# A change to a kernel

A Trainium2 kernel in Tile. Each change is traced through the code before it is run; then its result is given, and at the end why.

## The inputs

From the reference program:

~~~python
kernel_name = 'mk_prb_d2_jaxref_r8_4517a7'
~~~

The reference program's inputs, by name, type and shape:

~~~text
L0_attn_h: float32 [16, 256, 128]
L0_attn_Wqvk: float32 [128, 384]
L0_attn_Wo: float32 [128, 128]
L0_ffn_router_w: float32 [8, 128]
L0_ffn_router_b: float32 [8]
L0_ffn_W: float32 [8, 128, 256]
L0_ffn_V: float32 [8, 128, 256]
L0_ffn_W_out: float32 [8, 256, 128]
L1_attn_Wq: float32 [8, 16, 16]
L1_attn_Wk: float32 [8, 16, 16]
L1_attn_Wv: float32 [8, 16, 16]
L1_attn_W1: float32 [128, 128]
L1_attn_W2: float32 [128, 128]
L1_attn_gn_w: float32 [128]
L1_attn_gn_b: float32 [128]
L1_ffn_Wr: float32 [128, 8]
L1_ffn_br: float32 [8]
L1_ffn_W1: float32 [8, 128, 512]
L1_ffn_b1: float32 [8, 512]
L1_ffn_W2: float32 [8, 512, 128]
L1_ffn_b2: float32 [8, 128]
~~~

## The kernel

This version passes the check below. Parts that the changes do not touch are left out, as marked.

~~~python
import math
from contextlib import ExitStack, nullcontext
import numpy as np
import concourse.bass as bass
import concourse.tile as tile
from concourse import mybir
from concourse.masks import make_identity
from concourse._compat import with_exitstack
F32 = mybir.dt.float32
BF16 = mybir.dt.bfloat16
I32 = mybir.dt.int32
AF = mybir.ActivationFunctionType
ALU = mybir.AluOpType
AX = mybir.AxisListType
PSUM = bass.MemoryType.PSUM
DRAM = bass.MemoryType.DRAM
P = 128
EPS = 1e-5
NEG = -1.0e30
H0 = 16
E = 8
CAP = 256
NSLOT = E * CAP
DH = 256
H1 = 8
FF = 512
NFC = FF // P
TOP_P = 0.8
# ... lines 29 to 54 left out
):
    nc = tc.nc
    B, S, D = h.shape
    N = B * S
    NT = N // P
    NBLK = NT // 4
# ... lines 61 to 63 left out
    const = ctx.enter_context(tc.tile_pool(name="const", bufs=1))
    xpool = ctx.enter_context(tc.tile_pool(name="xpool", bufs=1))
    w1pool = ctx.enter_context(tc.tile_pool(name="w1pool", bufs=1))
    dram = ctx.enter_context(tc.tile_pool(name="dram", bufs=1, space=DRAM))
    def bc(ap, shape):
        return ap.to_broadcast(list(shape))
    def tt(o, a, b, op, eng=None):
        (eng or nc.vector).tensor_tensor(o, a, b, op)
    x = xpool.tile([P, NT, D], F32)
    wqvk_sb = w1pool.tile([P, 3 * D], F32)
# ... lines 74 to 77 left out
    ident = const.tile([P, P], F32)
    make_identity(nc, ident)
    ident_bf = const.tile([P, P], BF16)
    nc.vector.tensor_copy(ident_bf, ident)
    ones = const.tile([P, P], F32)
    nc.vector.memset(ones, 1.0)
    before = const.tile([P, P], F32)
    nc.gpsimd.affine_select(
        out=before, in_=ones, compare_op=ALU.is_gt, fill=0.0, base=0, pattern=[[1, P]], channel_multiplier=-1
    )
    cmask = const.tile([P, 4, P], BF16)
    nc.vector.memset(cmask, 0.0)
    nc.gpsimd.affine_select(
        out=cmask, in_=cmask, compare_op=ALU.is_ge, fill=NEG, base=0, pattern=[[0, 4], [-1, P]], channel_multiplier=1
    )
    hm16 = const.tile([P, 2], F32)
    nc.vector.tensor_reduce(hm16, ident.rearrange("p (g j r) -> p j g r", g=4, j=2), AX.XY, ALU.add)
    blk16 = const.tile([P, H1], F32)
    nc.vector.tensor_reduce(blk16, ident.rearrange("p (h r) -> p h r", h=H1), AX.X, ALU.add)
    lower = const.tile([P, E, E], BF16)
    lower_eq = const.tile([P, E, E], BF16)
    for m, cmp in ((lower, ALU.is_gt), (lower_eq, ALU.is_ge)):
        nc.vector.memset(m, 1.0)
        nc.gpsimd.affine_select(
            out=m, in_=m, compare_op=cmp, fill=0.0, base=0, pattern=[[1, E], [-1, E]], channel_multiplier=0
        )
    ebase = const.tile([P, E], F32)
    nc.gpsimd.iota(ebase, pattern=[[CAP, E]], base=0, channel_multiplier=0, allow_small_or_imprecise_dtypes=True)
    carry = const.tile([P, E, NT], F32)
    nc.vector.memset(carry, 1.0)
    nc.vector.memset(carry[:, :, 0:1], 0.0)
    WR = D + 2
    xbufs = [dram.tile([NSLOT, WR], F32, name=f"xbuf{k}") for k in range(2)]
    ybuf = dram.tile([NSLOT + 1, D], F32)
    big = ctx.enter_context(tc.tile_pool(name="big", bufs=1))
    wk = ctx.enter_context(tc.tile_pool(name="wk", bufs=2))
    ps = ctx.enter_context(tc.tile_pool(name="ps", bufs=8, space=PSUM))
    def bank(shape, name="sc"):
        return ps.tile(shape, F32, tag="sc", name=name)
    chain = {"on": False, "last": None}
    def pe(ins):
        if chain["on"] and chain["last"] is not None:
            tc.add_manual_dep(
                ins.ins,
                chain["last"].name,
                mybir.DependencyInfo(mybir.DependencyClass.NoSync, mybir.DependencyReason.DATA),
                reason="order",
            )
        chain["last"] = ins.ins
        return ins
    def matmul(*args, **kw):
        return pe(nc.tensor.matmul(*args, **kw))
    def transpose(*args):
        return pe(nc.tensor.transpose(*args))
    xnw = big.tile([P, NT, WR], F32, tag="xnw")
    xnT = big.tile([P, N], F32)
    def ln_stats(mv, t, k):
        st = wk.tile([P, 6], F32, tag="lnst", bufs=4, name="st")
        nc.vector.bn_stats(st, x[:, t, :])
        nc.vector.bn_aggr(mv[:, k, :], st)
    def rsqrt_of(o, var):
        nc.vector.tensor_scalar(o, var, EPS, None, ALU.add)
        nc.scalar.activation(o, o, AF.Sqrt)
        nc.vector.reciprocal(o, o)
    def normalize(o, t, mv, rstd, k):
        nc.vector.tensor_scalar(o, x[:, t, :], mv[:, k, 0:1], rstd[:, k : k + 1], ALU.subtract, ALU.mult)
    mv0 = big.tile([P, NT, 2], F32)
    rstd0 = big.tile([P, NT], F32)
    def transpose0(i):
        pT = bank([P, 4, P], "pT")
        for k in range(4):
            t = 4 * i + k
            normalize(xnw[:, t, 0:D], t, mv0, rstd0, t)
            transpose(pT[:, k, :], xnw[:, t, 0:D], ident)
        nc.scalar.copy(xnT[:, 512 * i : 512 * i + 512], pT.rearrange("p k n -> p (k n)"))
    wqk = w1pool.tile([P, 2, 2, P], F32)
    nc.gpsimd.memset(wqk, 0.0)
    r32 = w1pool.tile([P, 32], F32)
    nc.vector.tensor_reduce(r32, ident.rearrange("p (j r) -> p r j", j=4), AX.X, ALU.add)
    km = w1pool.tile([P, 2], F32)
    nc.vector.tensor_reduce(km, r32[:, 0:16].rearrange("p (a r) -> p a r", a=2), AX.X, ALU.add)
    qm = w1pool.tile([P, 2], F32)
    nc.vector.tensor_scalar(qm, km, 1.0 / math.sqrt(D), None, ALU.mult)
    kone = r32[:, 16:17]
    spread = w1pool.tile([H0, H0, 8], F32)
    nc.vector.tensor_copy(spread, bc(ident[0:H0, 0:H0].unsqueeze(2), [H0, H0, 8]))
    for t in range(8):
        ln_stats(mv0, t, t)
# ... lines 166 to 174 left out
    wo_sb = w1pool.tile([P, D], F32)
# ... lines 176 to 180 left out
    rw_sb = w1pool.tile([E, D], F32)
    nc.sync.dma_start(rw_sb, router_w)
    rb_sb = w1pool.tile([P, E], F32)
    nc.sync.dma_start(rb_sb, router_b.partition_broadcast(P))
    zeros = wk.tile([P, 8 * WR], F32, tag="pt0", name="zeros")
    nc.gpsimd.memset(zeros, 0.0)
    for xbuf in xbufs:
        for q in range(2):
            half = xbuf[q * NSLOT // 2 : (q + 1) * NSLOT // 2, :]
            nc.sync.dma_start(half.rearrange("(p r) d -> p (r d)", p=P), zeros)
    nc.sync.dma_start(ybuf[NSLOT : NSLOT + 1, :], zeros[0:1, 0:D])
    WV_sb = big.tile([P, 2, E, DH], F32, tag="WV")
    nc.sync.dma_start(WV_sb[:, 0], W.rearrange("e d f -> d e f"))
    nc.sync.dma_start(WV_sb[:, 1], V.rearrange("e d f -> d e f"))
    Wout_sb = big.tile([P, E, DH // P, D], F32)
    nc.sync.dma_start(Wout_sb, W_out.rearrange("e (c p) d -> p e c d", p=P))
    wst = w1pool.tile([P, 3, 16], F32)
    for i, wsrc in enumerate((Wq, Wk, Wv)):
        nc.sync.dma_start(wst[:, i, :], wsrc.rearrange("h d e -> (h d) e"))
    rW1_sb = w1pool.tile([P, D], F32)
    nc.sync.dma_start(rW1_sb, rW1)
    rW2_sb = w1pool.tile([P, D], F32)
    nc.sync.dma_start(rW2_sb, rW2)
    gnw_sb = w1pool.tile([P, 1], F32)
    nc.sync.dma_start(gnw_sb, gn_w.unsqueeze(1))
    gnb_sb = w1pool.tile([P, 1], F32)
    nc.sync.dma_start(gnb_sb, gn_b.unsqueeze(1))
    wr_sb = w1pool.tile([P, E], F32)
    nc.sync.dma_start(wr_sb, Wr)
    br_sb = w1pool.tile([P, E], F32)
    nc.sync.dma_start(br_sb, br.partition_broadcast(P))
    b1_sb = w1pool.tile([E * NFC, P], F32)
    nc.sync.dma_start(b1_sb, fb1.rearrange("e (c p) -> (e c) p", p=P))
    b2_sb = w1pool.tile([E, D], F32)
    nc.sync.dma_start(b2_sb, fb2)
    def project(n):
        cols = slice(S * n, S * n + S)
        kU = wk.tile([P, 2, S], F32, tag="kU", name="kU")
        qM = wk.tile([P, 2, 2, S], F32, tag="qM", name="qM")
        pq = bank([P, 2, S], "pq")
        pk = bank([P, 2, S], "pk")
        for m, o in ((0, pq), (1, pk)):
            for s in range(2):
                matmul(o[:, s, :], lhsT=wqk[:, m, s, :], rhs=xnT[:, cols], start=True, stop=True)
        for a in range(2):
            nc.scalar.activation(qM[:, :, a, :], pq, AF.Copy, scale=qm[:, a : a + 1])
        nc.vector.tensor_scalar(kU, pk, kone, None, ALU.add)
        pv = bank([P, 2, P], "pv")
        for t in range(2):
# ... lines 230 to 236 left out
        va = wk.tile([P, 2, 8, 32], F32, tag="va", bufs=3, name="va")
        va4 = va.rearrange("p k h (d a) -> p (k h) d a", a=4)
        nc.gpsimd.memset(va4[:, :, :, 2:4], 1.0)
        nc.vector.tensor_copy(va4[:, :, :, 0:2], pv.rearrange("p k (h a d) -> p (k h) d a", a=2, d=8))
        return kU, qM, va
    def top(ops, u, js, nm):
        kU, qM, _ = ops
        banks = {j: bank([P, 512], "top") for j in js}
        todo = {j: [] for j in js}
        for j in js:
            r = slice(32 * j, 32 * j + 32)
            if u == 0:
                matmul(banks[j], lhsT=ident_bf, rhs=cmask.rearrange("p j k -> p (j k)"), start=True, stop=True)
# ... lines 250 to 253 left out
            else:
# ... lines 255 to 257 left out
                for a in range(2):
                    todo[j].append((out[:, a], qM[r, s, a, P:S], kU[r, s, :], False, S))
        def after():
            for j in js:
                if u == 0:
                    o = nm[:, 0].rearrange("p (h j) -> p h j", j=4)[:, :, j]
                    i = banks[j].rearrange("p (a k) -> p a k", k=P)
                else:
                    o = nm[:, 1].rearrange("p (h j) -> p h j", j=4)[:, 2 * u - 2 : 2 * u, j]
                    i = banks[j].rearrange("p (a k) -> p a k", a=2)
                nc.vector.tensor_reduce(o, i, AX.X, ALU.max, negate=True)
        return todo, after
    def top_rows(ops, nm):
        qM = ops[1]
        pm = bank([16, S], "pm")
        for c in range(2):
            transpose(pm[:, c * P : c * P + P], nm[:, c, :], ident)
        mT = wk.tile([16, S], F32, tag="mT", name="mT")
        nc.vector.tensor_copy(mT, pm)
        for s in range(2):
            for a in range(2):
                h0 = 8 * s + 4 * a
                nc.sync.dma_start(qM[16:P:32, s, a, :], mT[h0 : h0 + 4, :])
    def weights(ops, u, js, pts):
        kU, qM, _ = ops
        if u not in pts:
            pts[u] = wk.tile([P, 4, 512], F32, tag="pt1" if u == 0 else "pt0", bufs=1 if u == 0 else 2, name="pt")
# ... lines 285 to 287 left out
        for j in js:
# ... lines 289 to 293 left out
            else:
                s = u - 1
                todo[j].append((banks[j], kU[r, s, 0:P], qM[r, s].rearrange("p a k -> p (a k)"), True, 2 * S))
        def after():
            for j in js:
                nc.scalar.activation(pt[:, j, :], banks[j], AF.Exp)
            diag = pt[:, js[0] : js[0] + 2, :]
            if u == 0:
                diag, m = diag.rearrange("p j (a q) -> p (j a) q", q=P), 8
            else:
                diag, m = diag.rearrange("p j (a q) -> p (j a) q", q=S)[:, :, 0:P], 4
            return nc.gpsimd.affine_select(
                out=diag,
                in_=diag,
                compare_op=ALU.is_ge,
                fill=0.0,
                base=0,
                pattern=[[0, m], [1, P]],
                channel_multiplier=-1,
            )
        return todo, after
    def together(*parts):
        todo = {}
        for t, _ in parts:
            todo.update(t)
        sent = dict.fromkeys(todo, 0)
        while any(todo.values()):
            j = min((k for k in todo if todo[k]), key=lambda k: sent[k])
            out, lhsT, rhs, start, n = todo[j].pop(0)
            matmul(out, lhsT=lhsT, rhs=rhs, start=start, stop=True, skip_group_check=True)
            sent[j] += n
        return [after() for _, after in parts]
    def values(ops, s, pts, num, dd):
        va = ops[2]
        av = bank([P, 2, S], "av")
        for j in range(4):
            matmul(
# ... lines 331 to 333 left out
                start=True,
                stop=False,
            )
        for j in range(4):
            matmul(
                av[32 * j : 32 * j + 32, :, P:S],
                lhsT=va[:, 1, 4 * s + j, :],
                rhs=pts[0][:, j, 256 * s : 256 * s + 256].rearrange("p (a q) -> p a q", a=2),
                start=False,
                stop=True,
            )
        sv = wk.tile([P, 2, S], F32, tag="sv", name="sv")
        nc.scalar.copy(sv, av)
        nc.sync.dma_start(dd[8 * s : 8 * s + 8, :].rearrange("(a j) q -> j a q", a=2), sv[2:P:32, :, :])
        for a in range(2):
            r = slice(64 * s + 32 * a, 64 * s + 32 * a + 32)
            nc.sync.dma_start(num[r, :], sv[a:P:4, a, :])
    def denominators(dd):
        dc = wk.tile([P, 32], F32, tag="dc", name="dc")
        nc.sync.dma_start(dc, dd.rearrange("r (c q) -> (r c) q", q=32))
        dr = wk.tile([P, 32], F32, tag="dr", name="dr")
        nc.vector.reciprocal(dr, dc)
        di = dram.tile([H0, S], F32, tag="di", bufs=3, name="di")
        nc.sync.dma_start(di.rearrange("r (c q) -> (r c) q", q=32), dr)
        den = wk.tile([H0, S], F32, tag="den", name="den")
        nc.sync.dma_start(den, di)
        return den
    def divide(num, den):
        pd = bank([P, S], "pd")
        matmul(pd, lhsT=spread.rearrange("r g d -> r (g d)"), rhs=den, start=True, stop=True)
        wv = wk.tile([P, S], F32, tag="wv", name="wv")
        tt(wv, num, pd, ALU.mult)
        return wv
    def project_out(n, wv):
        po = bank([P, 2, P], "po")
        for c in range(2):
            matmul(po[:, c, :], lhsT=wv[:, c * P : c * P + P], rhs=wo_sb, start=True, stop=True)
        t = 2 * n
        tt(x[:, t : t + 2, :], po, x[:, t : t + 2, :], ALU.add)
    idx = big.tile([P, 2, NT], I32)
    def pairwise(v, tie, nt, tags):
        vj = bc(v.unsqueeze(2), [P, nt, E, E])
        vi = bc(v.unsqueeze(3), [P, nt, E, E])
        g = wk.tile([P, nt, E, E], BF16, tag=tags[0], name="pw_g")
        q = wk.tile([P, nt, E * E], BF16, tag=tags[1], name="pw_q")
        q4 = q.rearrange("p t (i j) -> p t i j", i=E)
        tt(g, vj, vi, ALU.is_gt)
        tt(q4, vj, vi, ALU.is_equal)
        tt(q, q, bc(tie.rearrange("p i j -> p (i j)").unsqueeze(1), [P, nt, E * E]), ALU.mult)
        tt(g, g, q4, ALU.add)
        return g
    def route():
        rwT = w1pool.tile([P, E], F32)
        prw = bank([P, 512], "prw")
        transpose(prw[:, 0:E], rw_sb, ident[0:E, 0:E])
        nc.vector.tensor_copy(rwT, prw[:, 0:E])
        plog = bank([P, NT, E], "plog")
        for t in range(NT):
            matmul(plog[:, t, :], lhsT=xnT[:, t * P : t * P + P], rhs=rwT, start=True, stop=True)
        ra = wk.tile([P, 4, NT, E], F32, tag="qTm", name="ra")
        rb = wk.tile([P, 4, NT, E], F32, tag="qTm", name="rb")
        lg, rank, asg, pr = (ra[:, k] for k in range(4))
        pos, slot, oh = (rb[:, k] for k in range(3))
        tt(lg, plog, bc(rb_sb.unsqueeze(1), [P, NT, E]), ALU.add)
        yield
        g = pairwise(lg, lower, NT, ("s", "s"))
        yield
        nc.vector.tensor_reduce(rank, g, AX.X, ALU.add)
        nc.vector.tensor_scalar(asg, rank, 1.5, None, ALU.is_lt)
        for _ in range(4):
            yield
        pcnt = bank([P, 2, NT * E], "pcnt")
        asg_f = asg.rearrange("p t e -> p (t e)")
        matmul(pcnt[:, 0, :], lhsT=before, rhs=asg_f, start=True, stop=True)
        matmul(pcnt[:, 1, :], lhsT=ones, rhs=asg_f, start=True, stop=True)
        tot = wk.tile([P, E, NT], F32, tag="qs", name="tot")
        nc.vector.tensor_copy(tot, pcnt[:, 1, :].rearrange("p (t e) -> p e t", e=E))
        run = wk.tile([P, E, NT], F32, tag="qs", name="run")
        nc.vector.tensor_tensor_scan(
            run.rearrange("p e t -> p (e t)"),
            carry.rearrange("p e t -> p (e t)"),
            tot.rearrange("p e t -> p (e t)"),
            0.0,
            ALU.mult,
            ALU.add,
        )
        tt(run, run, tot, ALU.subtract)
        tt(pos, pcnt[:, 0, :].rearrange("p (t e) -> p t e", e=E), run.rearrange("p e t -> p t e"), ALU.add)
        tt(slot, pos, bc(ebase.unsqueeze(1), [P, NT, E]), ALU.add)
        yield
        val = wk.tile([P, 2, NT], F32, tag="rt", bufs=6, name="val")
        kept = wk.tile([P, 2, NT], F32, tag="rt", bufs=6, name="kept")
        for k in range(2):
            nc.vector.tensor_scalar(oh, rank, float(k), None, ALU.is_equal)
            pk = wk.tile([P, NT], F32, tag="pk", name="pk")
            sk = wk.tile([P, NT], F32, tag="sk", name="sk")
            for o, src in ((pk, pos), (sk, slot), (val[:, k, :], lg)):
                tt(pr, oh, src, ALU.mult)
                nc.vector.tensor_reduce(o, pr, AX.X, ALU.add)
            nc.vector.tensor_scalar(kept[:, k, :], pk, CAP - 0.5, None, ALU.is_lt)
            nc.vector.scalar_tensor_tensor(sk, sk, float(-NSLOT), kept[:, k, :], ALU.add, ALU.mult)
            nc.vector.tensor_scalar(idx[:, k, :], sk, float(NSLOT), None, ALU.add)
            yield
        ed = wk.tile([P, NT], F32, tag="rt", bufs=6, name="ed")
        tt(ed, val[:, 1, :], val[:, 0, :], ALU.subtract)
        nc.scalar.activation(ed, ed, AF.Exp)
        w0 = wk.tile([P, NT], F32, tag="rt", bufs=6, name="w0")
        nc.vector.tensor_scalar(w0, ed, 1.0, None, ALU.add)
        nc.vector.reciprocal(w0, w0)
        tt(ed, ed, w0, ALU.mult)
        for k, w in ((0, w0), (1, ed)):
            tt(xnw[:, :, D + k], w, kept[:, k, :], ALU.mult)
    def scatter(t, k):
        nc.gpsimd.indirect_dma_start(
            out=xbufs[k],
            out_offset=bass.IndirectOffsetOnAxis(ap=idx[:, k, t : t + 1], axis=0),
            in_=xnw[:, t, :],
            in_offset=None,
            bounds_check=NSLOT - 1,
            oob_is_err=False,
        )
    held = {}
    def expert_a(e):
        xk = wk.tile([P, 2, 2, WR], F32, tag="qTm", name="xk")
        for k in range(2):
            nc.sync.dma_start(xk[:, k], xbufs[k][e * CAP : (e + 1) * CAP, :].rearrange("(c p) d -> p c d", p=P))
        xs = wk.tile([P, 2, D], F32, tag="qs", name="xs")
        tt(xs, xk[:, 0, :, 0:D], xk[:, 1, :, 0:D], ALU.add)
        ws = wk.tile([P, 2], F32, tag="ws", bufs=4, name="ws")
        tt(ws, xk[:, 0, :, D], xk[:, 1, :, D + 1], ALU.add)
        pxs = bank([P, CAP], "pxs")
        for c in range(2):
            transpose(pxs[:, c * P : c * P + P], xs[:, c, :], ident)
        xsT = wk.tile([P, CAP], F32, tag="sq", name="xsT")
        nc.vector.tensor_copy(xsT, pxs)
        held[e] = [ws, xsT]
    def expert_b(e):
        xsT = held[e].pop()
        pb = bank([P, 2, CAP], "pb")
        pa = bank([P, 2, CAP], "pa")
        for o, w in ((pb, 1), (pa, 0)):
            for f in range(2):
                matmul(o[:, f, :], lhsT=WV_sb[:, w, e, f * P : f * P + P], rhs=xsT, start=True, stop=True)
        sb = wk.tile([P, 2, CAP], F32, tag="kT", name="sb")
        nc.scalar.activation(sb, pb, AF.Silu)
        hT = wk.tile([P, 2, CAP], F32, tag="s", name="ehT")
        tt(hT, pa, sb, ALU.mult)
        held[e].append(hT)
    def expert_c(e):
        ws, hT = held.pop(e)
        py = bank([P, 2, D], "py")
        for c in range(2):
            for f in range(2):
                matmul(
                    py[:, c, :],
                    lhsT=hT[:, f, c * P : c * P + P],
                    rhs=Wout_sb[:, e, f, :],
                    start=(f == 0),
                    stop=(f == 1),
                )
        ys = wk.tile([P, 2, D], F32, tag="rg", name="ys")
        for c in range(2):
            nc.scalar.activation(ys[:, c, :], py[:, c, :], AF.Copy, scale=ws[:, c : c + 1])
        nc.sync.dma_start(ybuf[e * CAP : (e + 1) * CAP, :].rearrange("(c p) d -> p c d", p=P), ys)
    def experts():
        for e in range(E + 2):
            if 0 <= e - 2:
                expert_c(e - 2)
            if 0 <= e - 1 < E:
                expert_b(e - 1)
            if e < E:
                expert_a(e)
            yield
    def combine(t, k):
        nc.gpsimd.indirect_dma_start(
            out=x[:, t, :],
            out_offset=None,
            in_=ybuf,
            in_offset=bass.IndirectOffsetOnAxis(ap=idx[:, k, t : t + 1], axis=0),
            compute_op=ALU.add,
        )
    lin = np.linspace(np.log(1.0 / 512.0), np.log(1.0 / 32.0), H1)
    gammas = (1.0 - np.exp(lin)).astype(np.float32)
    lng = [float(np.log(np.float64(g))) for g in gammas]
    decay = w1pool.tile([P, H1, P], F32)
    kdec = w1pool.tile([P, H1], F32)
    qdec = w1pool.tile([P, P], F32)
    wqk1 = w1pool.tile([P, 2, H1, 16], F32)
    wtok = w1pool.tile([P, 2 * D + E], F32)
    avg = w1pool.tile([P, H1], F32)
    b1T = w1pool.tile([P, E * NFC], F32)
    vms = [w1pool.tile([P, 2, 4, 4, 16], F32, name=f"vm{k}") for k in range(3)]
    prob = big.tile([P, NT, E], F32)
    gate = big.tile([P, NT, E], F32)
    retd = [dram.tile([P, 512], F32, name=f"retd{i}") for i in range(NBLK)]
    gstd = [dram.tile([H1, 512], F32, name=f"gstd{i}") for i in range(NBLK)]
    def prepare1():
        dist = wk.tile([P, P], F32, tag="ks", name="dist")
        nc.gpsimd.iota(dist, pattern=[[1, P]], base=0, channel_multiplier=-1, allow_small_or_imprecise_dtypes=True)
        for hd in range(H1):
            nc.scalar.activation(decay[:, hd, :], dist, AF.Exp, scale=lng[hd])
        nc.gpsimd.affine_select(
            out=decay,
            in_=decay,
            compare_op=ALU.is_ge,
            fill=0.0,
            base=0,
            pattern=[[0, H1], [1, P]],
            channel_multiplier=-1,
        )
        back = w1pool.tile([P, 1], F32)
        nc.gpsimd.iota(
            back, pattern=[[0, 1]], base=P - 1, channel_multiplier=-1, allow_small_or_imprecise_dtypes=True
        )
        lrow = w1pool.tile([P, H1], F32)
        for hd in range(H1):
            nc.gpsimd.memset(lrow[:, hd : hd + 1], lng[hd])
        nc.scalar.activation(kdec, lrow, AF.Exp, scale=back)
        tt(lrow, lrow, blk16, ALU.mult)
        lcol = w1pool.tile([P, 1], F32)
        nc.vector.tensor_reduce(lcol, lrow, AX.X, ALU.add)
        ahead = wk.tile([P, P], F32, tag="st", name="ahead")
        nc.gpsimd.iota(ahead, pattern=[[1, P]], base=1, channel_multiplier=0, allow_small_or_imprecise_dtypes=True)
        nc.scalar.activation(qdec, ahead, AF.Exp, scale=lcol)
        vmean = w1pool.tile([P, 1], F32)
        nc.vector.tensor_reduce(vmean, wst[:, 2, :], AX.X, ALU.add)
        nc.vector.tensor_scalar(vmean, vmean, 1.0 / 16.0, None, ALU.mult)
        nc.vector.tensor_scalar(wst[:, 2, :], wst[:, 2, :], vmean, None, ALU.subtract)
        for o, i in ((wqk1[:, 0], 0), (wqk1[:, 1], 1), (wtok[:, 0:D], 2), (wtok[:, D + E : 2 * D + E], 1)):
            if i == 2 or o.shape[1] != H1:
                o = o.rearrange("p (h e) -> p h e", h=H1)
            tt(
                o,
                bc(wst[:, i, :].unsqueeze(1), [P, H1, 16]),
                bc(blk16.unsqueeze(2), [P, H1, 16]),
                ALU.mult,
            )
        nc.vector.tensor_copy(wtok[:, D : D + E], wr_sb)
        nc.vector.tensor_scalar(avg, blk16, 1.0 / 16.0, None, ALU.mult)
        pb1 = bank([P, E * NFC], "pb1")
        transpose(pb1, b1_sb, ident[0 : E * NFC, 0 : E * NFC])
        nc.vector.tensor_copy(b1T, pb1)
        for vm in vms:
            nc.gpsimd.memset(vm, 0.0)
    def norm1(i):
        mv = wk.tile([P, 4, 2], F32, tag="mv1", name="mv1")
        for k in range(4):
            ln_stats(mv, 4 * i + k, k)
        rstd = wk.tile([P, 4], F32, tag="rstd1", name="rstd1")
        rsqrt_of(rstd, mv[:, :, 1])
        xn1 = wk.tile([P, 4, D], F32, tag="xn1", bufs=1, name="xn1")
        for k in range(4):
            normalize(xn1[:, k, :], 4 * i + k, mv, rstd, k)
        return xn1
    def transpose1(i, xn1):
        pT = bank([P, 4, P], "pT")
        for k in range(4):
            transpose(pT[:, k, :], xn1[:, k, :], ident)
        nc.scalar.copy(xnT[:, 512 * i : 512 * i + 512], pT.rearrange("p k n -> p (k n)"))
    def retention_in(i):
# ... lines 594 to 596 left out
        qTm = wk.tile([P, 2, 512], F32, tag="qTm", name="qTm")
        nc.scalar.activation(qTm[:, 0, :], pq, AF.Copy, scale=hm16[:, 0:1])
        nc.scalar.activation(qTm[:, 1, :], pq, AF.Copy, scale=hm16[:, 1:2])
        qs = wk.tile([P, 2, P], F32, tag="qs", name="qs")
        tt(qs, pq.rearrange("p (b c n) -> p b c n", b=2, c=2)[:, :, 1], bc(qdec.unsqueeze(1), [P, 2, P]), ALU.mult)
        pk = bank([P, 512], "pk1")
        matmul(pk, lhsT=wqk1[:, 1].rearrange("p h e -> p (h e)"), rhs=xnT[:, cols], start=True, stop=True)
        kT = wk.tile([P, 512], F32, tag="kT", name="kT")
        nc.scalar.copy(kT, pk)
        return qTm, qs, kT
    def scores1(n, ops1):
        qTm, _, kT = ops1
        b0 = (n % 2) * S
        s = wk.tile([P, 4, 2, 2, P], F32, tag="s", name="s")
# ... lines 611 to 623 left out
    def tokens(n):
# ... lines 625 to 630 left out
        ks = wk.tile([P, H1, 16], F32, tag="ks", name="ks")
# ... lines 632 to 641 left out
    def state(tok):
        vm, ks = tok
        pst = bank([P, 4, 2, 16], "pst")
        matmul(
            pst, lhsT=ks.rearrange("p h d -> p (h d)"), rhs=vm[:, 0, :, 0:4:3, :], start=True, stop=True
        )
        st = wk.tile([P, H1, 16], F32, tag="st", name="st1")
        tt(st, pst.rearrange("p j a e -> p (j a) e"), bc(blk16.unsqueeze(2), [P, H1, 16]), ALU.mult)
        return vm, st
    def retained(n, ops1, s, tok, rg):
        _, qs, _ = ops1
# ... lines 653 to 673 left out
        half = slice((n % 2) * S, (n % 2) * S + S)
        sq = wk.tile([P, S], F32, tag="sq", name="sq")
        nc.scalar.activation(sq, pret, AF.Square)
        nc.scalar.copy(rg[:, half], pret)
        return sq
    def variance(n, sq, pvar):
        matmul(pvar[:, (n % 2) * S : (n % 2) * S + S], lhsT=avg, rhs=sq, start=True, stop=True)
    def group_std(i, rg, pvar):
        nc.sync.dma_start(retd[i], rg)
        v8 = wk.tile([H1, 512], F32, tag="v8", bufs=1, name="v8")
        nc.scalar.copy(v8, pvar)
        dv = dram.tile([H1, 512], F32, tag="dv", bufs=2, name="dv")
        nc.sync.dma_start(dv, v8)
        vc = wk.tile([P, 32], F32, tag="vc", name="vc")
        nc.sync.dma_start(vc, dv.rearrange("r (c q) -> (r c) q", q=32))
        rsqrt_of(vc, vc)
        nc.sync.dma_start(gstd[i].rearrange("r (c q) -> (r c) q", q=32), vc)
    def gates(i):
        p = prob[:, 4 * i : 4 * i + 4, :]
        red = wk.tile([P, 4], F32, tag="red", name="red")
        nc.vector.tensor_reduce(red, p, AX.X, ALU.max)
        tt(p, p, bc(red.unsqueeze(2), [P, 4, E]), ALU.subtract)
        nc.scalar.activation(p, p, AF.Exp)
        nc.vector.tensor_reduce(red, p, AX.X, ALU.add)
        nc.vector.reciprocal(red, red)
        tt(p, p, bc(red.unsqueeze(2), [P, 4, E]), ALU.mult)
        g = pairwise(p, lower_eq, 4, ("pw_g", "pw_q"))
        cnt = wk.tile([P, 4, E], F32, tag="cnt", name="cnt")
        nc.vector.tensor_reduce(cnt, g, AX.X, ALU.add)
        gp = wk.tile([P, 4, E, E], F32, tag="gp", bufs=1, name="gp")
        tt(gp, g, bc(p.unsqueeze(2), [P, 4, E, E]), ALU.mult)
        cum = wk.tile([P, 4, E], F32, tag="cum", name="cum")
        nc.vector.tensor_reduce(cum, gp, AX.X, ALU.add)
        nc.vector.tensor_scalar(cum, cum, TOP_P, None, ALU.is_lt)
        nc.vector.tensor_scalar(cnt, cnt, 1.5, None, ALU.is_lt)
        tt(cum, cum, cnt, ALU.max)
        tt(gate[:, 4 * i : 4 * i + 4, :], p, cum, ALU.mult)
    def layer1(i):
        xn1 = norm1(i)
        yield
        transpose1(i, xn1)
        yield
        ops1 = retention_in(i)
        rg = wk.tile([P, 512], F32, tag="rg", name="rg")
        yield
        s0 = scores1(2 * i, ops1)
        tok0 = tokens(2 * i)
        yield
        tok0 = state(tok0)
        tok1 = tokens(2 * i + 1)
        yield
        s1 = scores1(2 * i + 1, ops1)
        tok1 = state(tok1)
        yield
        sq0 = retained(2 * i, ops1, s0, tok0, rg)
        yield
        sq1 = retained(2 * i + 1, ops1, s1, tok1, rg)
        pvar = bank([H1, 512], "pvar")
        variance(2 * i, sq0, pvar)
        yield
        gates(i)
        variance(2 * i + 1, sq1, pvar)
        group_std(i, rg, pvar)
    def norms0():
        for t in range(8, NT):
            ln_stats(mv0, t, t)
            if t % 8 == 7:
                yield
        rsqrt_of(rstd0[:, 8:NT], mv0[:, 8:NT, 1])
        for i in range(2, NBLK):
            transpose0(i)
            yield
    def scatters():
        for t in range(NT):
            for k in range(2):
                scatter(t, k)
            yield
    def combines(i):
        for k in range(2):
            for t in range(4 * i, 4 * i + 4, 2):
                combine(t, k)
                combine(t + 1, k)
                yield
    def one(f):
        f()
        yield
    def load1():
        for q in range(4):
            es = slice(2 * q, 2 * q + 2)
            nc.sync.dma_start(fW1_sb[:, es, :], fW1[es].rearrange("e d f -> d e f"))
            nc.sync.dma_start(fW2_sb[:, es, :, :], fW2[es].rearrange("e (c p) d -> p e c d", p=P))
    NF = 8
    def after(portion, *gens):
        return [portion, [g for g in gens]]
    beside = [
        after(0, norms0(), route(), scatters()),
        after(7 * NF - 2, experts(), one(prepare1)),
    ]
    beside += [after((8 + i) * NF, combines(i)) for i in range(NBLK)]
    beside += [after((8 + i) * NF + 7, layer1(i)) for i in range(NBLK - 1)]
    at = {"portion": 0}
    def fill(select=None):
        with tc.issue_after(select.ins) if select is not None else nullcontext():
            for start, gens in beside:
                while gens and start <= at["portion"]:
                    try:
                        next(gens[0])
                        break
                    except StopIteration:
                        gens.pop(0)
        at["portion"] += 1
    ops = {}
# ... lines 786 to 788 left out
    for n in range(B):
        maxima[n] = None
    maxima[0] = wk.tile([P, 2, 16], F32, tag="nm", name="nm")
    for u in range(3):
        together(top(ops[0], u, (0, 1), maxima[0]), top(ops[0], u, (2, 3), maxima[0]))
    top_rows(ops[0], maxima[0])
    chain["on"] = True
    chain["last"] = None
    prev = None
    fW1_sb = fW2_sb = None
    for n in range(B):
        pts = {}
        num = wk.tile([P, S], F32, tag="num", name="num")
        dd = dram.tile([H0, S], F32, tag="dd", bufs=3, name="dd")
        if n + 1 < B:
            maxima[n + 1] = wk.tile([P, 2, 16], F32, tag="nm", name="nm")
# ... lines 805 to 813 left out
        if n + 1 < B:
            top_rows(ops[n + 1], maxima[n + 1])
        if prev is not None:
            wv = divide(*prev)
        values(ops[n], 1, pts, num, dd)
        fill()
        if prev is not None:
            project_out(n - 1, wv)
        prev = num, denominators(dd)
        fill()
        if n == 8:
            fW1_sb = big.tile([P, E, FF], F32, tag="WV", name="fW1_sb")
            fW2_sb = big.tile([P, E, NFC, D], F32, tag="xnw", name="fW2_sb")
            load1()
    chain["on"] = False
    for _, gens in beside:
        for g in gens:
            for _ in g:
                pass
    project_out(B - 1, divide(*prev))
    for _ in layer1(NBLK - 1):
        pass
    for i in range(NBLK):
        cols = slice(512 * i, 512 * i + 512)
        xb = x[:, 4 * i : 4 * i + 4, :]
        rb = wk.tile([P, 512], F32, tag="rg", name="rb")
        nc.sync.dma_start(rb, retd[i])
        gs = wk.tile([P, 512], F32, tag="va", bufs=3, name="gs")
# ... lines 842 to 845 left out
        si = wk.tile([P, 512], F32, tag="kT", name="si")
        nc.scalar.activation(si, pg, AF.Silu)
        rT = wk.tile([P, 512], F32, tag="kU", name="rT")
# ... lines 849 to 853 left out
        gT = wk.tile([E, 4, P], F32, tag="sv", name="gT")
# ... lines 855 to 860 left out
        for e in range(E):
            hT = wk.tile([P, NFC, 512], F32, tag="pt0", name="hT")
# ... lines 863 to 886 left out
_INS = [
# ... lines 888 to 909 left out
_OUTS = [((16, 256, 128), "float32")]
def kernel(**inputs):
# ... lines 912 to 915 left out
    for name in _INS:
        a = np.ascontiguousarray(inputs[name])
        arrays[f"in_{name}_dram"] = a
        args.append(
            nc.dram_tensor(f"in_{name}_dram", a.shape, mybir.dt.from_np(a.dtype), kind="ExternalInput").ap()
        )
    for i, (shape, dtype) in enumerate(_OUTS):
        dt = mybir.dt.from_np(np.dtype(dtype))
        args.append(nc.dram_tensor(f"out_{i}_dram", shape, dt, kind="ExternalOutput").ap())
# ... lines 925 to 930 left out
~~~

## The check

Each version is built for the chip and then run in the instruction-level simulator with its race detector on. The run must end, and the outputs must be finite and agree with the reference within bounds. A version can fail by a data race, a semaphore race, a deadlock, NaN or inf, wrong values, a read of memory that it has not written, or a refusal by the build. The simulator fills memory that was never written with NaN and refuses most reads of bytes that still belong to an earlier tile. Tile gives a tile its slot at its first write; tiles of one tag take their slots in the order in which the code first writes them, while other ready work may be reordered; a deadlock over slots is found when the kernel is built.

## Change 1, to the kernel above

~~~diff
--- before.py
+++ after.py
@@ -20,7 +20,7 @@
 H0 = 16
 E = 8
 CAP = 256
-NSLOT = E * CAP
+NCH = CAP // 128
 DH = 256
 H1 = 8
 FF = 512
@@ -101,14 +101,27 @@
         nc.gpsimd.affine_select(
             out=m, in_=m, compare_op=cmp, fill=0.0, base=0, pattern=[[1, E], [-1, E]], channel_multiplier=0
         )
-    ebase = const.tile([P, E], F32)
-    nc.gpsimd.iota(ebase, pattern=[[CAP, E]], base=0, channel_multiplier=0, allow_small_or_imprecise_dtypes=True)
+    eid = const.tile([P, E], F32)
+    nc.gpsimd.iota(eid, pattern=[[1, E]], base=0, channel_multiplier=0, allow_small_or_imprecise_dtypes=True)
+    slots = const.tile([P, CAP], F32)
+    nc.gpsimd.iota(slots, pattern=[[1, CAP]], base=0, channel_multiplier=0, allow_small_or_imprecise_dtypes=True)
+    slotc = const.tile([P, NCH], F32)
+    nc.gpsimd.iota(slotc, pattern=[[P, NCH]], base=0, channel_multiplier=1, allow_small_or_imprecise_dtypes=True)
+    tile0 = const.tile([P, 1], F32)
+    for j in range(4):
+        nc.gpsimd.iota(
+            tile0[32 * j : 32 * j + 32],
+            pattern=[[0, 1]],
+            base=0,
+            channel_multiplier=P,
+            allow_small_or_imprecise_dtypes=True,
+        )
     carry = const.tile([P, E, NT], F32)
     nc.vector.memset(carry, 1.0)
     nc.vector.memset(carry[:, :, 0:1], 0.0)
-    WR = D + 2
-    xbufs = [dram.tile([NSLOT, WR], F32, name=f"xbuf{k}") for k in range(2)]
-    ybuf = dram.tile([NSLOT + 1, D], F32)
+    WR = D + E + 1
+    xtab = dram.tile([N + 1, WR], F32)
+    ytab = dram.tile([2 * (N + 1), D], F32)
     big = ctx.enter_context(tc.tile_pool(name="big", bufs=1))
     wk = ctx.enter_context(tc.tile_pool(name="wk", bufs=2))
     ps = ctx.enter_context(tc.tile_pool(name="ps", bufs=8, space=PSUM))
@@ -182,13 +195,13 @@
     nc.sync.dma_start(rw_sb, router_w)
     rb_sb = w1pool.tile([P, E], F32)
     nc.sync.dma_start(rb_sb, router_b.partition_broadcast(P))
-    zeros = wk.tile([P, 8 * WR], F32, tag="pt0", name="zeros")
+    zeros = wk.tile([P, 8 * D], F32, tag="pt0", name="zeros")
     nc.gpsimd.memset(zeros, 0.0)
-    for xbuf in xbufs:
-        for q in range(2):
-            half = xbuf[q * NSLOT // 2 : (q + 1) * NSLOT // 2, :]
-            nc.sync.dma_start(half.rearrange("(p r) d -> p (r d)", p=P), zeros)
-    nc.sync.dma_start(ybuf[NSLOT : NSLOT + 1, :], zeros[0:1, 0:D])
+    nc.sync.dma_start(xtab[N : N + 1, :], zeros[0:1, 0:WR])
+    for k in range(2):
+        for q in range(4):
+            r = k * (N + 1) + q * N // 4
+            nc.sync.dma_start(ytab[r : r + N // 4, :].rearrange("(p r) d -> p (r d)", p=P), zeros)
     WV_sb = big.tile([P, 2, E, DH], F32, tag="WV")
     nc.sync.dma_start(WV_sb[:, 0], W.rearrange("e d f -> d e f"))
     nc.sync.dma_start(WV_sb[:, 1], V.rearrange("e d f -> d e f"))
@@ -370,7 +383,8 @@
             matmul(po[:, c, :], lhsT=wv[:, c * P : c * P + P], rhs=wo_sb, start=True, stop=True)
         t = 2 * n
         tt(x[:, t : t + 2, :], po, x[:, t : t + 2, :], ALU.add)
-    idx = big.tile([P, 2, NT], I32)
+    idx = big.tile([P, E, NCH], I32)
+    idx_f = big.tile([P, E, NCH], F32)
     def pairwise(v, tie, nt, tags):
         vj = bc(v.unsqueeze(2), [P, nt, E, E])
         vi = bc(v.unsqueeze(3), [P, nt, E, E])
@@ -392,81 +406,137 @@
             matmul(plog[:, t, :], lhsT=xnT[:, t * P : t * P + P], rhs=rwT, start=True, stop=True)
         ra = wk.tile([P, 4, NT, E], F32, tag="qTm", name="ra")
         rb = wk.tile([P, 4, NT, E], F32, tag="qTm", name="rb")
-        lg, rank, asg, pr = (ra[:, k] for k in range(4))
-        pos, slot, oh = (rb[:, k] for k in range(3))
+        lg, rank, first, second = (ra[:, k] for k in range(4))
+        pr = rb[:, 0]
+        asg = rb[:, 1].rearrange("p t e -> p (t e)").rearrange("p (e t) -> p e t", e=E)
         tt(lg, plog, bc(rb_sb.unsqueeze(1), [P, NT, E]), ALU.add)
         yield
         g = pairwise(lg, lower, NT, ("s", "s"))
         yield
         nc.vector.tensor_reduce(rank, g, AX.X, ALU.add)
-        nc.vector.tensor_scalar(asg, rank, 1.5, None, ALU.is_lt)
-        for _ in range(4):
-            yield
-        pcnt = bank([P, 2, NT * E], "pcnt")
-        asg_f = asg.rearrange("p t e -> p (t e)")
-        matmul(pcnt[:, 0, :], lhsT=before, rhs=asg_f, start=True, stop=True)
-        matmul(pcnt[:, 1, :], lhsT=ones, rhs=asg_f, start=True, stop=True)
-        tot = wk.tile([P, E, NT], F32, tag="qs", name="tot")
-        nc.vector.tensor_copy(tot, pcnt[:, 1, :].rearrange("p (t e) -> p e t", e=E))
-        run = wk.tile([P, E, NT], F32, tag="qs", name="run")
-        nc.vector.tensor_tensor_scan(
-            run.rearrange("p e t -> p (e t)"),
-            carry.rearrange("p e t -> p (e t)"),
-            tot.rearrange("p e t -> p (e t)"),
-            0.0,
-            ALU.mult,
-            ALU.add,
-        )
-        tt(run, run, tot, ALU.subtract)
-        tt(pos, pcnt[:, 0, :].rearrange("p (t e) -> p t e", e=E), run.rearrange("p e t -> p t e"), ALU.add)
-        tt(slot, pos, bc(ebase.unsqueeze(1), [P, NT, E]), ALU.add)
-        yield
-        val = wk.tile([P, 2, NT], F32, tag="rt", bufs=6, name="val")
-        kept = wk.tile([P, 2, NT], F32, tag="rt", bufs=6, name="kept")
-        for k in range(2):
-            nc.vector.tensor_scalar(oh, rank, float(k), None, ALU.is_equal)
-            pk = wk.tile([P, NT], F32, tag="pk", name="pk")
-            sk = wk.tile([P, NT], F32, tag="sk", name="sk")
-            for o, src in ((pk, pos), (sk, slot), (val[:, k, :], lg)):
-                tt(pr, oh, src, ALU.mult)
-                nc.vector.tensor_reduce(o, pr, AX.X, ALU.add)
-            nc.vector.tensor_scalar(kept[:, k, :], pk, CAP - 0.5, None, ALU.is_lt)
-            nc.vector.scalar_tensor_tensor(sk, sk, float(-NSLOT), kept[:, k, :], ALU.add, ALU.mult)
-            nc.vector.tensor_scalar(idx[:, k, :], sk, float(NSLOT), None, ALU.add)
-            yield
-        ed = wk.tile([P, NT], F32, tag="rt", bufs=6, name="ed")
+        nc.vector.tensor_scalar(asg.rearrange("p e t -> p t e"), rank, 1.5, None, ALU.is_lt)
+        yield
+        yield from search(asg)
+        val = wk.tile([P, 2, NT], F32, tag="rt", bufs=3, name="val")
+        nc.vector.tensor_scalar(first, rank, 0.0, None, ALU.is_equal)
+        nc.vector.tensor_scalar(second, rank, 1.0, None, ALU.is_equal)
+        nc.vector.tensor_reduce(val[:, 0, :], lg, AX.X, ALU.max)
+        tt(pr, second, lg, ALU.mult)
+        nc.vector.tensor_reduce(val[:, 1, :], pr, AX.X, ALU.add)
+        tt(pr, second, bc(eid.unsqueeze(1), [P, NT, E]), ALU.mult)
+        nc.vector.tensor_reduce(xnw[:, :, D + E], pr, AX.X, ALU.add)
+        ed = wk.tile([P, NT], F32, tag="rt", bufs=3, name="ed")
         tt(ed, val[:, 1, :], val[:, 0, :], ALU.subtract)
         nc.scalar.activation(ed, ed, AF.Exp)
-        w0 = wk.tile([P, NT], F32, tag="rt", bufs=6, name="w0")
+        yield
+        w0 = wk.tile([P, NT], F32, tag="rt", bufs=3, name="w0")
         nc.vector.tensor_scalar(w0, ed, 1.0, None, ALU.add)
         nc.vector.reciprocal(w0, w0)
         tt(ed, ed, w0, ALU.mult)
-        for k, w in ((0, w0), (1, ed)):
-            tt(xnw[:, :, D + k], w, kept[:, k, :], ALU.mult)
-    def scatter(t, k):
-        nc.gpsimd.indirect_dma_start(
-            out=xbufs[k],
-            out_offset=bass.IndirectOffsetOnAxis(ap=idx[:, k, t : t + 1], axis=0),
-            in_=xnw[:, t, :],
-            in_offset=None,
-            bounds_check=NSLOT - 1,
-            oob_is_err=False,
-        )
+        tt(first, first, bc(w0.unsqueeze(2), [P, NT, E]), ALU.mult)
+        tt(second, second, bc(ed.unsqueeze(2), [P, NT, E]), ALU.mult)
+        tt(xnw[:, :, D : D + E], first, second, ALU.add)
+        table = xtab[0:N, :].rearrange("(t p) d -> p t d", p=P)
+        for q in range(8):
+            ts = slice(4 * q, 4 * q + 4)
+            nc.sync.dma_start(table[:, ts, :], xnw[:, ts, :])
+        yield
+    def search(asg):
+        pcnt = bank([P, 2, E * NT], "pcnt")
+        asg_f = asg.rearrange("p e t -> p (e t)")
+        matmul(pcnt[:, 0, :], lhsT=before, rhs=asg_f, start=True, stop=True)
+        matmul(pcnt[:, 1, :], lhsT=ones, rhs=asg_f, start=True, stop=True)
+        tot = wk.tile([P, E * NT], F32, tag="qs", name="tot")
+        nc.vector.tensor_copy(tot, pcnt[:, 1, :])
+        run = wk.tile([P, E, NT], F32, tag="s", name="run")
+        run_f = run.rearrange("p e t -> p (e t)")
+        nc.vector.tensor_tensor_scan(run_f, carry.rearrange("p e t -> p (e t)"), tot, 0.0, ALU.mult, ALU.add)
+        tt(tot, run_f, tot, ALU.subtract)
+        come = wk.tile([P, E * NT], F32, tag="qs", name="come")
+        tt(come, pcnt[:, 0, :], tot, ALU.add)
+        tt(come, come, asg_f, ALU.add)
+        yield
+        pcT = bank([P, 512], "pcT")
+        for h in range(2):
+            transpose(pcT[:, h * P : h * P + P], come[:, h * P : h * P + P], ident)
+            matmul(
+                pcT[:, 2 * P + h : 2 * P + h + 1],
+                lhsT=tot[0:1, h * P : h * P + P],
+                rhs=ones[0:1, 0:1],
+                start=True,
+                stop=True,
+                skip_group_check=True,
+            )
+        by = wk.tile([P, 2, P], F32, tag="sq", name="by")
+        nc.vector.tensor_copy(by, pcT[:, 0 : 2 * P].rearrange("p (h k) -> p h k", h=2))
+        lim = wk.tile([P, 4], F32, tag="lim", bufs=1, name="lim")
+        nc.vector.tensor_copy(lim[:, 0:2], pcT[:, 2 * P : 2 * P + 2])
+        nc.vector.tensor_copy(lim[:, 2:4], by[:, :, P - 1])
+        within = wk.tile([P, 2, CAP], F32, tag="kT", name="within")
+        for h in range(2):
+            nc.vector.tensor_scalar(within[:, h, :], slots, lim[:, h : h + 1], None, ALU.is_ge)
+            nc.vector.scalar_tensor_tensor(
+                within[:, h, :], slots, lim[:, 2 + h : 3 + h], within[:, h, :], ALU.is_lt, ALU.mult
+            )
+        for h in range(2):
+            nc.vector.tensor_copy(by[:, h, P - 1 : P], tile0)
+        yield
+        leq = wk.tile([P, 2 * NCH, P - 1], BF16, tag="rg", name="leq")
+        for e2 in range(0, E, 2):
+            pw = bank([P, 2, NCH, P], "pw")
+            for k in range(2):
+                r = slice(32 * ((e2 + k) % 4), 32 * ((e2 + k) % 4) + 32)
+                for c in range(NCH):
+                    matmul(
+                        pw[:, k, c, :],
+                        lhsT=within[r, (e2 + k) // 4, c * P : c * P + P],
+                        rhs=by[r, (e2 + k) // 4, :],
+                        start=True,
+                        stop=True,
+                    )
+            pw4 = pw.rearrange("p k c n -> p (k c) n")
+            for k in range(2):
+                tt(
+                    leq[:, k * NCH : k * NCH + NCH, :],
+                    pw[:, k, :, 0 : P - 1],
+                    bc(slotc.unsqueeze(2), [P, NCH, P - 1]),
+                    ALU.is_le,
+                )
+            o = idx_f[:, e2 : e2 + 2, :].rearrange("p k c -> p (k c)")
+            nc.vector.tensor_reduce(o, leq, AX.X, ALU.add)
+            tt(o, o, pw4[:, :, P - 1], ALU.add)
+            if e2 % 4 == 2:
+                yield
+        void = wk.tile([P, E, NCH], F32, tag="void", bufs=1, name="void")
+        tt(void, bc(slotc.unsqueeze(1), [P, E, NCH]), bc(run[:, :, NT - 1 : NT], [P, E, NCH]), ALU.is_ge)
+        nc.vector.scalar_tensor_tensor(idx_f, void, float(N - (P - 1)), idx_f, ALU.mult, ALU.add)
+        nc.vector.tensor_copy(idx, idx_f)
+        yield
     held = {}
+    def gather(e):
+        xk = wk.tile([P, NCH, WR], F32, tag="qTm", name="xk")
+        for c in range(NCH):
+            nc.gpsimd.indirect_dma_start(
+                out=xk[:, c, :],
+                out_offset=None,
+                in_=xtab,
+                in_offset=bass.IndirectOffsetOnAxis(ap=idx[:, e, c : c + 1], axis=0),
+            )
+        held[e] = [xk]
     def expert_a(e):
-        xk = wk.tile([P, 2, 2, WR], F32, tag="qTm", name="xk")
-        for k in range(2):
-            nc.sync.dma_start(xk[:, k], xbufs[k][e * CAP : (e + 1) * CAP, :].rearrange("(c p) d -> p c d", p=P))
-        xs = wk.tile([P, 2, D], F32, tag="qs", name="xs")
-        tt(xs, xk[:, 0, :, 0:D], xk[:, 1, :, 0:D], ALU.add)
-        ws = wk.tile([P, 2], F32, tag="ws", bufs=4, name="ws")
-        tt(ws, xk[:, 0, :, D], xk[:, 1, :, D + 1], ALU.add)
+        xk = held[e].pop()
+        ws = wk.tile([P, NCH], F32, tag="ws", bufs=4, name="ws")
+        nc.vector.tensor_copy(ws, xk[:, :, D + e])
+        to = wk.tile([P, NCH], I32, tag="to", bufs=4, name="to")
+        snd = wk.tile([P, NCH], F32, tag="snd", bufs=2, name="snd")
+        nc.vector.tensor_scalar(snd, xk[:, :, D + E], float(e), float(N + 1), ALU.is_equal, ALU.mult)
+        tt(to, snd, idx_f[:, e, :], ALU.add)
         pxs = bank([P, CAP], "pxs")
-        for c in range(2):
-            transpose(pxs[:, c * P : c * P + P], xs[:, c, :], ident)
+        for c in range(NCH):
+            transpose(pxs[:, c * P : c * P + P], xk[:, c, 0:D], ident)
         xsT = wk.tile([P, CAP], F32, tag="sq", name="xsT")
         nc.vector.tensor_copy(xsT, pxs)
-        held[e] = [ws, xsT]
+        held[e] = [to, ws, xsT]
     def expert_b(e):
         xsT = held[e].pop()
         pb = bank([P, 2, CAP], "pb")
@@ -480,7 +550,7 @@
         tt(hT, pa, sb, ALU.mult)
         held[e].append(hT)
     def expert_c(e):
-        ws, hT = held.pop(e)
+        to, ws, hT = held.pop(e)
         py = bank([P, 2, D], "py")
         for c in range(2):
             for f in range(2):
@@ -494,24 +564,35 @@
         ys = wk.tile([P, 2, D], F32, tag="rg", name="ys")
         for c in range(2):
             nc.scalar.activation(ys[:, c, :], py[:, c, :], AF.Copy, scale=ws[:, c : c + 1])
-        nc.sync.dma_start(ybuf[e * CAP : (e + 1) * CAP, :].rearrange("(c p) d -> p c d", p=P), ys)
+        for c in range(NCH):
+            nc.gpsimd.indirect_dma_start(
+                out=ytab,
+                out_offset=bass.IndirectOffsetOnAxis(ap=to[:, c : c + 1], axis=0),
+                in_=ys[:, c, :],
+                in_offset=None,
+            )
     def experts():
-        for e in range(E + 2):
-            if 0 <= e - 2:
-                expert_c(e - 2)
+        for e in range(E + 3):
+            if 0 <= e - 3:
+                expert_c(e - 3)
+            if 0 <= e - 2 < E:
+                expert_b(e - 2)
             if 0 <= e - 1 < E:
-                expert_b(e - 1)
+                expert_a(e - 1)
             if e < E:
-                expert_a(e)
+                gather(e)
             yield
-    def combine(t, k):
-        nc.gpsimd.indirect_dma_start(
-            out=x[:, t, :],
-            out_offset=None,
-            in_=ybuf,
-            in_offset=bass.IndirectOffsetOnAxis(ap=idx[:, k, t : t + 1], axis=0),
-            compute_op=ALU.add,
-        )
+    def combine(i):
+        for k in range(2):
+            r = k * (N + 1) + 512 * i
+            ym = wk.tile([P, 4, D], F32, tag="ym", name="ym")
+            nc.sync.dma_start(ym, ytab[r : r + 512, :].rearrange("(t p) d -> p t d", p=P))
+            held["y", i, k] = ym
+        yield
+        yield
+        for k in range(2):
+            tt(x[:, 4 * i : 4 * i + 4, :], x[:, 4 * i : 4 * i + 4, :], held.pop(("y", i, k)), ALU.add)
+            yield
     lin = np.linspace(np.log(1.0 / 512.0), np.log(1.0 / 32.0), H1)
     gammas = (1.0 - np.exp(lin)).astype(np.float32)
     lng = [float(np.log(np.float64(g))) for g in gammas]
@@ -743,17 +824,6 @@
         for i in range(2, NBLK):
             transpose0(i)
             yield
-    def scatters():
-        for t in range(NT):
-            for k in range(2):
-                scatter(t, k)
-            yield
-    def combines(i):
-        for k in range(2):
-            for t in range(4 * i, 4 * i + 4, 2):
-                combine(t, k)
-                combine(t + 1, k)
-                yield
     def one(f):
         f()
         yield
@@ -766,10 +836,10 @@
     def after(portion, *gens):
         return [portion, [g for g in gens]]
     beside = [
-        after(0, norms0(), route(), scatters()),
-        after(7 * NF - 2, experts(), one(prepare1)),
+        after(0, norms0(), route()),
+        after(4 * NF, experts(), one(prepare1)),
     ]
-    beside += [after((8 + i) * NF, combines(i)) for i in range(NBLK)]
+    beside += [after((8 + i) * NF, combine(i)) for i in range(NBLK)]
     beside += [after((8 + i) * NF + 7, layer1(i)) for i in range(NBLK - 1)]
     at = {"portion": 0}
     def fill(select=None):
~~~

### Trace

1. Hunks in order.
   - Constants: `NSLOT` goes, and `NCH = CAP // 128` = 2 comes.
   - Setup: `eid`, `slots`, `slotc` and `tile0` replace `ebase`. `WR` goes from 130 to 137. DRAM `xtab` [4097,137] and `ytab` [8194,128] replace the old buffers.
   - Zero fill: `zeros` [P,1024] in tag "pt0" fills `xtab` row N and the real rows of `ytab`.
   - `idx` becomes [P,8,2] I32, and `idx_f` F32 is added.
   - `route`/`search`: new layouts, banks `pcnt`, `pcT` and four `pw`, tags "qs", "s", "sq", "kT", "rg", "rt", "lim", "void".
   - Experts: a `gather` stage in tag "qTm", tags "to" and "snd", and an indirect scatter into `ytab`.
   - `combine`: plain loads into tag "ym", then vector adds.
   - Schedule: `scatters` and `combines` go, and experts start at portion 32.

2. Sizes: N = 4096, NT = 32, NBLK = 8. The fill pieces at q = 0..3 start at rows 0, 1024, 2048, 3072 (k=0) and 4097, 5121, 6145, 7169 (k=1). Each covers 128 × 8 rows. Rows 4096 and 8193 stay unfilled. Does anything read them? `combine` reads 512 rows from `k * (N + 1) + 512 * i`: rows 0..511 at i=0, 1536..2047 at i=3, 3584..4095 at i=7, and 4097..8192 for k=1. Neither dump row is read. `zeros[0:1, 0:WR]` takes 137 of 1024 columns.

3. Who writes `xtab` before `gather`? Columns 0..127 of `xnw` come from `normalize`, column 136 from the reduce into `xnw[:, :, D + E]`, and columns 128..135 from `tt(xnw[:, :, D : D + E], first, second, ALU.add)`. Eight DMAs then write four tiles each, covering rows 0..4095, and `zeros` writes row 4096. Every readable row is written, and the accesses go through Tile's dependency records.

4. Timing of the generators: `norms0` has 3 + 6 yields, portions 0..8. `route` has 3 + 5 + 2 yields, portions 9..18. Experts start at 32 and yield 11 times, through 42; `prepare1` follows at 43. `fW1_sb` and `fW2_sb` are requested after 72 fills, so the last printed reads of `WV_sb` and `xnw` are already written in the code.

5. Slots: "qTm" holds `ra` and `rb`, both finished by portion 18; `xk` then rotates, and `expert_a(e-1)` precedes `gather(e)` within a trip. "s" gives `run` a slot after `g` and `q`; the last reader of `g` is the `rank` reduce. "rt" with 3 buffers serves exactly `val`, `ed`, `w0`. "to" and "ws" hold three live tiles of four. "ym" takes two per block, consumed within four portions, while blocks are eight apart. No cycle appears. The growth is near 5 KiB, from "ym" (4096 B), `slots` (1024 B) and `xnw` (896 B), partly offset by "rt", "pk" and "sk". The total is not formed here.

6. Is the prefix count right? `before[p, j]` is 1 for j > p, so `pcnt[:, 0, :]` is the exclusive count within a tile. The scan restarts where `carry` is 0, at t=0 of each expert. `tot` becomes the exclusive prefix over tiles, and `come` the inclusive rank. After the transpose, partition 32*(e%4)+t of half e//4 holds tile t of expert e. `lim[:, 0:2]` is the start, and `lim[:, 2:4]`, copied before column 127 is overwritten, the end. `within` is thus one-hot over tiles for a real slot.

7. Is the token index right? Row slice r selects expert e2+k. For a slot in tile t, columns 0..126 give that tile's ranks, and the number ≤ slot is the offset of the token; column 127 gives 128t from `tile0`. A void slot gets 127 zeros counted, then `N - (P - 1)` = 3969 added: 4096. For e=0 a void row has `D + E` equal to 0, so `to` is 4096 + 4097 = 8193, the last row. Other experts send it to 4096. Writers of a repeated dump row all bring the same zeros here, from `xtab` row N, and step 2 shows the dump rows are unread.

8. Operand legality: `tt(o, o, pw4[:, :, P - 1], ALU.add)`, the `leq` compare and `come` each have one PSUM input. GpSimd touches only SBUF and DRAM here. `pw` is 2 × 2 × 128 fp32 = 2048 B, one bank.

9. Could matmuls overlap in `pcT`? The transposes use all 128 rows, and both one-row matmuls use `tot[0:1, ...]`, row tile 0. No two distinct row tiles meet there, so the `pcT` suspicion closes on that slice.

10. Now `pw`. The lines are `pw = bank([P, 2, NCH, P], "pw")`, `r = slice(32 * ((e2 + k) % 4), ...)` and `matmul(pw[:, k, c, :], lhsT=within[r, ...], rhs=by[r, ...])`.
    - Trip e2=0: k=0 has rows 0..31 and writes columns 0..127 and 128..255. k=1 has rows 32..63 and writes columns 256..383 and 384..511.
    - Trip e2=2: rows 64..95, then 96..127, in another bank.
    - Trip e2=6: rows 64..95 and 96..127 again.
    
    In every trip two row tiles write one bank, and each write has 128 output partitions, so all four quadrants are shared.

11. Does anything hold the k=1 write until the k=0 write ends? `pe` adds only a `NoSync` edge between consecutive matmuls, which is queue order. No other engine's instruction stands between the second k=0 matmul and the first k=1 matmul. The Trainium skill's TensorE page states that matmuls with distinct row groups run concurrently, starting about 4 ns apart. In-order finishing does not separate writes that overlap.

12. Do disjoint columns save it? The PSUM page of the Trainium skill states that two TensorE writes from different row tiles of one tiling mode into one bank × quadrant raise `PSUM_COLLISION` at four or more fp32 columns, and that software must synchronise them. Here each write has 128 columns. Tile's own ordering leaves this pair with queue order only. `top` avoids the situation with one bank per j: `banks = {j: bank([P, 512], "top") for j in js}`. The suspicion stands.

13. Remaining places: `expert_c` writes `ytab` rows through `to`, and Tile orders those writes against the zero fill and the `ym` loads as accesses of one tile. The adds into `x` precede `layer1(i)` by several portions: combine i=6 starts at 112, layer 1 at 119. These close.

14. Weighing: the index arithmetic, buffers and slots trace clean. The unsynchronised pair of row tiles in each `pw` bank occurs in all four trips on every schedule, before any expert runs. The forecast is a PSUM bank conflict between TensorE writes, reported as a race; the remaining doubt is whether the detector models the overlap of row tiles.

Verdict before the run: it fails with a data race (chance of passing: 17 in 100).

### Result

The version failed with a data race.

~~~text
PsumBankConflict: PSUM bank conflict (core 0): PE WRITE(pw_964) and the earlier PE WRITE(pw_964) both use PSUM bank 4, partitions 0-31, and nothing orders them: the earlier instruction is PE instruction #336 and engine PE is only synchronized with PE instructions through #309. PSUM collision: two Tensor Engine matmuls from different row tiles (stationary operands at SBUF partitions 0 and 32, tiling mode 32x128) write the same PSUM bank quadrant (partitions 0-127 and 0-127) without ordering. The PE array runs different row tiles of one tiling mode concurrently; on trn2 this is NRT error 1004 (PSUM_COLLISION) at 4 or more fp32 columns per matmul and silently wrong sums at 1-2 columns.
Prior Instruction I-966 :  PE Matmult out=[dt.float32@pw_964_set+128:[[512, 128], [1, 128]]] in=[dt.float32@by_893_set:[[256, 32], [1, 128]], dt.float32@within_898_set+128:[[512, 32], [1, 128]]] start_tensor_calc=True stop_tensor_calc=True tile_size=(32, 128) tile_position=(0, 0) 
Current Instruction I-967 :  PE Matmult out=[dt.float32@pw_964_set+256:[[512, 128], [1, 128]]] in=[dt.float32@by_893_set+8192:[[256, 32], [1, 128]], dt.float32@within_898_set+16384:[[512, 32], [1, 128]]] start_tensor_calc=True stop_tensor_calc=True tile_size=(32, 128) tile_position=(32, 0) 
~~~

## Trying a fix

Steps 10 to 12 found this fault. `pw_964` is the first trip's bank: I-966 is `k=0, c=1` at column 128 with row position 0, and I-967 is `k=1, c=0` at column 256 with row position 32. Each row tile needs its own bank.

~~~diff
--- before.py
+++ after.py
@@ -484,10 +484,10 @@
         leq = wk.tile([P, 2 * NCH, P - 1], BF16, tag="rg", name="leq")
         for e2 in range(0, E, 2):
-            pw = bank([P, 2, NCH, P], "pw")
+            pw = [bank([P, NCH, P], "pw") for _ in range(2)]
             for k in range(2):
                 r = slice(32 * ((e2 + k) % 4), 32 * ((e2 + k) % 4) + 32)
                 for c in range(NCH):
                     matmul(
-                        pw[:, k, c, :],
+                        pw[k][:, c, :],
                         lhsT=within[r, (e2 + k) // 4, c * P : c * P + P],
                         rhs=by[r, (e2 + k) // 4, :],
@@ -495,9 +495,8 @@
                         stop=True,
                     )
-            pw4 = pw.rearrange("p k c n -> p (k c) n")
             for k in range(2):
                 tt(
                     leq[:, k * NCH : k * NCH + NCH, :],
-                    pw[:, k, :, 0 : P - 1],
+                    pw[k][:, :, 0 : P - 1],
                     bc(slotc.unsqueeze(2), [P, NCH, P - 1]),
                     ALU.is_le,
@@ -505,5 +504,7 @@
             o = idx_f[:, e2 : e2 + 2, :].rearrange("p k c -> p (k c)")
             nc.vector.tensor_reduce(o, leq, AX.X, ALU.add)
-            tt(o, o, pw4[:, :, P - 1], ALU.add)
+            for k in range(2):
+                ok = idx_f[:, e2 + k, :]
+                tt(ok, ok, pw[k][:, :, P - 1], ALU.add)
             if e2 % 4 == 2:
                 yield
~~~

Each `pw[k]` now receives matmuls of one row slice only, and a bank passes to another row tile after the vector reads. A trip takes two of the eight banks, as `expert_b` already does, and the values are unchanged. The remaining risk is a fault in the parts the failed run may not have reached: the gathers, the scatters with repeated dump rows, and the loads in `combine`. Chance of passing: 70 in 100.

The patched version passed the check.

The run confirms that the `pw` conflict is gone and that the gathers, scatters and loads behind it satisfy the check; the patched version was not run on a chip. The patch cures the fault. It gives up no part of the change: the two row tiles may still overlap, in separate banks, at one more bank per trip and a second vector add. "Each row tile needs its own bank" is too strict: an enforced wait between the writes would also do.

## Why change 1 failed

The deciding rule, from the Trainium skill's PSUM page, is that software must order writes of different row tiles of one tiling mode into one bank × quadrant; disjoint columns do not help. Before the change `route` had no such pair: its `pcnt` matmuls use full 128-row operands. A chip would be harmed: the page measured an error at four or more fp32 columns, and each matmul here has 128.

The trace in hindsight. The trace's forecast was right; steps 10 to 12 decided it.

Step 5 is false in "three live tiles of four": in a trip `expert_c(e - 3)` is written before `expert_a(e - 1)`, so in code order at most two "to" tiles and two "ws" tiles are live. The conclusion about slots stands.

Step 4's "after 72 fills" rests on left-out lines of the main loop, since only two `fill()` calls are printed there, though `NF = 8` agrees. Step 5's space total was left open.

The first result settles step 14's doubt: the detector does model row-tile overlap. The patched version's pass shows that the remaining slots, space and index arithmetic satisfy the check. No second fault appeared.

To carry over. When a change packs several matmuls into one PSUM bank, compare the start partitions of their stationary operands: different row tiles of one tiling mode writing the same bank × quadrant need ordering beyond the TensorE queue, even at disjoint columns.
